# A change to a kernel

A Trainium2 kernel in raw Bass. Each change is traced through the code before it is run; then its result is given, and at the end why.

## The inputs

From the reference program:

~~~python
kernel_name = 'mk_gnn_resnorm_d2_gnn_r8_903ce2'
~~~

The reference program's inputs, by name, type and shape:

~~~text
x: float32 [6250, 128]
src: int32 [106250]
dst: int32 [106250]
edge_attr_4: float32 [106250, 4]
edge_attr_8: float32 [106250, 8]
L0_gnn_w_ih: float32 [512, 128]
L0_gnn_w_hh: float32 [512, 128]
L0_gnn_b_ih: float32 [512]
L0_gnn_b_hh: float32 [512]
L0_gnn_w_lin: float32 [128, 128]
L0_gnn_b_lin: float32 [128]
L1_gnn_W_up_s: float32 [32, 32]
L1_gnn_W_up_v: float32 [32, 32]
L1_gnn_A1: float32 [8, 64]
L1_gnn_b1: float32 [64]
L1_gnn_A2: float32 [64, 64]
L1_gnn_b2: float32 [64]
L1_gnn_A3: float32 [64, 128]
L1_gnn_W_out_s: float32 [64, 32]
L1_gnn_W_out_v: float32 [64, 32]
~~~

## The kernel

This version passes the check below. Parts that the changes do not touch are left out, as marked.

~~~python
from contextlib import ExitStack
import numpy as np
import concourse.bass as bass
from concourse import mybir
F32 = mybir.dt.float32
F32R = mybir.dt.float32r
I32 = mybir.dt.int32
BF16 = mybir.dt.bfloat16
ALU = mybir.AluOpType
ACT = mybir.ActivationFunctionType
P = 128
NODES, DIM, HID = 6250, 128, 128
EDGES = 106250
STEPS = EDGES // NODES
MUL = 32
NODE_TILES = -(-NODES // P)
NODE_COLS = NODE_TILES * P
LAST_ROWS = NODES - (NODE_TILES - 1) * P
CHUNK = 512
CHUNKS = [(c, min(CHUNK, NODE_COLS - c)) for c in range(0, NODE_COLS, CHUNK)]
NCH = len(CHUNKS)
FOURS = [range(n, min(n + 4, NODE_TILES)) for n in range(0, NODE_TILES, 4)]
WORK = [(t, c) for t in range(STEPS) for c in range(NCH)]
GATES = (0, 2, 1, 3)
GROUP = 8
HALF = GROUP // 2
# ... lines 27 to 46 stand in the diff
        def sb(name, shape, dt=F32, scope=ctx):
            return scope.enter_context(nc.sbuf_tensor(name, shape, dt))
        def ps(name, shape, dt=F32, scope=ctx):
            return scope.enter_context(nc.psum_tensor(name, shape, dt))
        def sem(name):
            return ctx.enter_context(nc.semaphore(name))
        x1 = sb("x1", [P, NODE_TILES, DIM])
        dst = sb("dst", [P, EDGE_TILES])
        rel = sb("rel", [P, EDGE_TILES])
# ... lines 56 to 62 stand in the diff
        w_up = sb("w_up", [P, P])
        a1 = sb("a1", [P, GROUP * P])
# ... lines 65 to 79 stand in the diff
        def flat_view(tile):
            return tile[:].rearrange("p a n -> p (a n)")
        def flat(tile, slot):
            return tile[:, slot].rearrange("p a n -> p (a n)")
        def root(act_e, c, s_mom, s_sqrt):
            tiles = slice(FOURS[c][0], FOURS[c][-1] + 1)
            act_e.wait_ge(s_mom, c + 1)
            act_e.activation(rstd[:, tiles], moments[:, tiles, 1], ACT.Sqrt, bias=eps[:]).then_inc(s_sqrt, 1)
        def normalise(dve, residual, s_sum, s_st, s_mom, s_sqrt, s_rstd, s_norm):
            def moments_of(c):
                dve.wait_ge(s_st, c + 1)
                for n in FOURS[c]:
                    last = dve.bn_aggr(moments[:, n, :], stats[:, n, :])
                last.then_inc(s_mom, 1)
            def invert(c):
                tiles = slice(FOURS[c][0], FOURS[c][-1] + 1)
                dve.wait_ge(s_sqrt, c + 1)
                dve.reciprocal(rstd[:, tiles], rstd[:, tiles]).then_inc(s_rstd, 1)
            def stats_of(c):
                dve.wait_ge(s_sum, c + 1)
                for n in FOURS[c]:
                    last = dve.bn_stats(stats[:, n, :], x1[:, n, :])
                last.then_inc(s_st, 1)
            def scale_rows(c):
                dve.wait_ge(s_rstd, c + 1)
                for n in FOURS[c]:
                    last = dve.tensor_scalar(x1[:, n, :], x1[:, n, :], moments[:, n, 0:1], rstd[:, n:n + 1],
                                             ALU.subtract, ALU.mult)
                last.then_inc(s_norm, 1)
            n = len(FOURS)
            for c in range(n + 2):
# ... lines 111 to 113 left out
                    moments_of(c - 1)
                if c >= 2:
                    invert(c - 2)
                if c < n:
                    stats_of(c)
# ... lines 119 to 126 stand in the diff
            x_t = cell
            in_rows = rows.rearrange("p s j n -> p (s j) n")
            w_ih = act[:, 0, 0, :]
            inside, inside2 = (act[:, 1].rearrange("p g n -> p (g n)")[:, i:i + EDGE_TILES] for i in (0, 1024))
            seq_index = sb("seq_index", [P, NODE_TILES * STEPS], I32, scope=scope)
            lin_t = sb("lin_t", [P, 2, CHUNK], scope=scope)
            dst_int = flat_view(lin_t).bitcast(I32)[:, 0:EDGE_TILES]
# ... lines 134 to 136 left out
            w_hi = sb("w_hi", [P, 4 * HID], F32R, scope=scope)
            w_lo = sb("w_lo", [P, 4 * HID], F32R, scope=scope)
            lin_hi = sb("lin_hi", [P, P], F32R, scope=scope)
            lin_lo = sb("lin_lo", [P, P], F32R, scope=scope)
            h_hi = sb("h_hi", [P, NODE_COLS], F32R, scope=scope)
# ... lines 142 to 145 left out
            s_wts, s_idx, s_rest = sem("s_wts"), sem("s_idx"), sem("s_rest")
            s_xt = [sem(f"s_xt{i}") for i in range(5)]
            s_in, s_sumb, s_set, s_hi_x, s_lo_x = (sem(n) for n in ("s_in", "s_sumb", "s_set", "s_hi_x", "s_lo_x"))
# ... lines 149 to 158 left out
            def copy_row(engine, n, copy):
# ... lines 160 to 162 left out
                copy(in_rows[:, n % 8, :], banks[n % 8][:]).then_inc(s_row[n % 2], 1)
            with nc.Block() as block:
                @block.sync
                def _(sp):
                    sp.dma_start(w_ih, t["w_ih"]).then_inc(s_wts, 16)
                    for i in range(len(parts)):
                        sp.dma_start(x_t[:, part_cols(i)], t["x_t"][:, part_cols(i)]).then_inc(s_xt[i], 16)
                    sp.dma_start(dst_int, t["dst"]).then_inc(s_const, 16)
                    sp.dma_start(base_row[:], t["base_row"]).then_inc(s_const, 16)
                    for tile, name in ((w_hh, "w_hh"), (w_lin[:], "w_lin"), (ident[:], "ident"),
                                       (seq_index[:], "seq_index"), (bias2[:], "bias2")):
                        sp.dma_start(tile, t[name]).then_inc(s_idx, 16)
                    for n in range(NODE_TILES):
                        sp.wait_ge(s_row[n % 2], n // 2 + 1)
                        sp.dma_start(t["gates"][n * P:(n + 1) * P, :], in_rows[:, n % 8, :]).then_inc(s_store[n % 8], 16)
                    for i in range(8):
                        sp.wait_ge(s_store[i], 16 * len(range(i, NODE_TILES, 8)))
# ... lines 180 to 187 stand in the diff
                    for i, part in enumerate(parts):
                        pe.wait_ge(s_lo_x, i + 2)
                        for n in map(int, part):
                            if n >= 8:
                                pe.wait_ge(s_row[n % 2], n // 2 - 3)
                            nodes = slice(n * P, (n + 1) * P)
                            for x, w in ((h_lo, w_hi), (h_hi, w_lo), (h_hi, w_hi)):
                                last = pe.matmul(banks[n % 8][:], x[:, nodes], w[:], start=(x is h_lo),
                                                 stop=(x is h_hi and w is w_hi))
                            last.then_inc(s_in, 1)
                    pe.wait_ge(s_set, 1)
                    pe.wait_ge(s_row[1], NODE_TILES // 2)
                    pe.wait_ge(s_prep, 5)
                    pe.matmul(banks[7][0:1, 0:1], count[:], ones[:, 0:1], start=True, stop=True).then_inc(s_count, 1)
                @block.scalar
                def _(act_e):
                    def high(i):
                        act_e.wait_ge(s_xt[i], 16)
                        act_e.activation(h_hi[:, part_cols(i)], x_t[:, part_cols(i)], ACT.Copy).then_inc(s_hi_x, 1)
# ... lines 207 to 215 left out
                def _(dve):
                    def low(i):
# ... lines 218 to 224 left out
                    low(0)
                    low(1)
                    def as_number():
                        dve.wait_ge(s_const, 32)
                        dve.tensor_copy(dst[:], dst_int).then_inc(s_prep, 1)
                    def relative():
                        dve.wait_ge(s_prep, 1)
                        dve.tensor_tensor(rel[:], dst[:], base_row[:], ALU.subtract).then_inc(s_prep, 1)
                    def not_before():
                        dve.wait_ge(s_prep, 2)
# ... lines 235 to 241 stand in the diff
                        dve.tensor_reduce(count[:], inside2, mybir.AxisListType.X, ALU.add).then_inc(s_prep, 1)
                    def high_weights():
                        dve.wait_ge(s_idx, 16 * 5)
                        dve.tensor_tensor(bias2[:, 0:4], bias2[:, 0:4], bias2[:, 4:8], ALU.add)
# ... lines 246 to 250 left out
                    for i, part in enumerate(parts):
                        for n in map(int, part):
                            if n % 2 == 0:
                                copy_row(dve, n, dve.tensor_copy)
                                if n >= NODE_TILES // 4 and besides:
                                    besides.pop(0)()
                            if n == part[0] + 1 and i + 2 < len(parts):
                                low(i + 2)
# ... lines 259 to 261 left out
                    dve.tensor_scalar(missed[:], banks[7][0:1, 0:1], float(EDGES), float(ROUNDS - 1),
                                      ALU.is_lt, ALU.mult).then_inc(s_prep, 1)
                    dve.wait_ge(s_prep, 6)
                    dve.tensor_scalar(rounds_word[:], missed[:], 1.0, None, ALU.add).then_inc(s_prep, 1)
                    dve.wait_ge(s_prep, 7)
            with nc.Block() as block:
# ... lines 268 to 274 stand in the diff
                    large += [(attr[:, k, :], t["attr4"][:, k * EDGE_TILES:(k + 1) * EDGE_TILES]) for k in range(4)]
                    loads = small + large
                    for i, (tile, source) in enumerate(loads):
                        sp.wait_ge(s_act, 8 * (i + 1))
                        sp.dma_start(tile, source).then_inc(s_rest, 16)
                    sp.wait_ge(s_rest, 16 * len(loads))
                @block.gpsimd
                def _(pool):
                    pool.wait_ge(s_idx, 64)
                    for k, (step, c) in enumerate(WORK):
# ... lines 285 to 288 left out
                        c0, width = CHUNKS[c]
                        for j in range(width // P):
                            col = (c0 // P + j) * STEPS + step
# ... lines 292 to 296 left out
                def _(pe):
                    landed = [0] * 4
                    pe.wait_ge(s_idx, 64)
                    for k, (step, c) in enumerate(WORK):
                        c0, width = CHUNKS[c]
# ... lines 302 to 305 left out
                        for q, gate in enumerate(GATES):
                            bank, cols = banks[4 * (k % 2) + q], slice(gate * HID, (gate + 1) * HID)
                            for j in range(width // P):
                                last = pe.matmul(bank[:, j * P:(j + 1) * P], rows[:, k % 4, j, cols], ident[:],
                                                 is_transpose=True, start=(j == 0), stop=False,
                                                 skip_group_check=True)
# ... lines 312 to 317 left out
                        for q, gate in enumerate(GATES):
                            bank, cols = banks[4 * (k % 2) + q], slice(gate * HID, (gate + 1) * HID)
# ... lines 320 to 349 left out
                def _(dve):
                    def hidden_product(k):
                        width = CHUNKS[WORK[k][1]][1]
# ... lines 353 to 355 left out
                    def hidden_hi(k):
                        c0, width = CHUNKS[WORK[k][1]]
                        dve.wait_ge(s_new, k + 1)
                        dve.tensor_copy(h_hi[:, c0:c0 + width], act[:, k % 2, 3, 0:width]).then_inc(s_hi, 1)
                    def hidden_lo(k):
                        c0, width = CHUNKS[WORK[k][1]]
# ... lines 362 to 367 left out
                    for k, (step, c) in enumerate(WORK):
                        c0, width = CHUNKS[c]
                        here = cell[:, c0:c0 + width]
# ... lines 371 to 379 left out
                        if step:
                            dve.wait_ge(s_act, 4 * k + 3)
                            dve.tensor_tensor(gates[:, 1], gates[:, 1], here, ALU.mult).then_inc(s_fc, 1)
                        if k:
                            hidden_hi(k - 1)
                        if step:
                            dve.wait_ge(s_ig, n)
                            dve.wait_ge(s_fc, n)
                            dve.tensor_tensor(here, gates[:, 0], gates[:, 1], ALU.add).then_inc(s_cell, 1)
# ... lines 389 to 393 left out
                    hidden_lo(len(WORK) - 1)
            x1t = tanh_c[:].rearrange("p a (b d) -> p a b d", d=P)
            s_po, s_sum, s_st, s_mom, s_sqrt, s_rstd, s_norm = (sem(n) for n in (
                "s_po", "s_sum", "s_st", "s_mom", "s_sqrt", "s_rstd", "s_norm"))
# ... lines 398 to 408 stand in the diff
                    def linear(c):
                        if c >= 2:
                            pe.wait_ge(s_lin, c - 1)
                        width, c0 = P * len(FOURS[c]), P * FOURS[c][0]
                        for w, h in ((lin_lo, h_hi), (lin_hi, h_lo), (lin_hi, h_hi)):
                            last = pe.matmul(banks[c % 2][:, 0:width], w[:], h[:, c0:c0 + width], start=(w is lin_lo),
                                             stop=(w is lin_hi and h is h_hi))
                        last.then_inc(s_po, 1)
                    def turn_back(c):
# ... lines 418 to 420 left out
                        for j in range(len(FOURS[c])):
                            cols = slice(j * P, (j + 1) * P)
                            last = pe.transpose(banks[6 + c % 2][:, cols], lin_t[:, c % 2, cols], ident[:])
                        last.then_inc(s_back, 1)
                    def turn(c):
                        pe.wait_ge(s_norm, c + 1)
                        if c >= 2:
                            pe.wait_ge(s_x1c, c - 1)
                        for j, n in enumerate(FOURS[c]):
                            last = pe.transpose(banks[2 + c % 2][:, j * P:(j + 1) * P], x1[:, n, :], ident[:])
                        last.then_inc(s_x1t, 1)
                    def project(c):
                        pe.wait_ge(s_x1c, c + 1)
                        if c >= 2:
                            pe.wait_ge(s_up, c - 1)
                        for j, n in enumerate(FOURS[c]):
                            last = pe.matmul(banks[4 + c % 2][:, j * P:(j + 1) * P], x1t[:, c % 2, j, :], w_up[:],
                                             start=True, stop=True)
                        last.then_inc(s_upp, 1)
# ... lines 440 to 449 left out
                def _(dve):
                    def residual(c):
                        tiles = FOURS[c]
                        here = x1[:, tiles[0]:tiles[-1] + 1, :]
# ... lines 454 to 458 left out
                def _(act_e):
                    def copy_linear(c):
                        width = P * len(FOURS[c])
# ... lines 462 to 466 left out
                    def copy_turned(c):
                        width = P * len(FOURS[c])
                        act_e.wait_ge(s_x1t, c + 1)
                        if c >= 2:
                            act_e.wait_ge(s_upp, c - 1)
                        act_e.activation(flat(x1t, c % 2)[:, 0:width], banks[2 + c % 2][:, 0:width],
                                         ACT.Copy).then_inc(s_x1c, 1)
                    def copy_projected(c):
                        width = P * len(FOURS[c])
                        act_e.wait_ge(s_upp, c + 1)
                        if c >= 2:
                            act_e.wait_ge(s_table[c % 2], 16 * (c // 2))
                        act_e.activation(flat(up, c % 2)[:, 0:width], banks[4 + c % 2][:, 0:width], ACT.Copy,
                                         scale=float(1 / np.sqrt(np.float32(MUL)))).then_inc(s_up, 1)
                    for c in range(len(FOURS) + 5):
                        if c < len(FOURS):
                            copy_linear(c)
                        if 2 <= c < len(FOURS) + 2:
                            root(act_e, c - 2, s_mom, s_sqrt)
                        if 4 <= c < len(FOURS) + 4:
                            copy_turned(c - 4)
                        if 5 <= c:
# ... lines 489 to 519 stand in the diff
                @block.sync
                def _(sp):
                    for s in range(EDGE_TILES // SUPER):
                        if s >= 2:
                            sp.wait_ge(e_p1, GROUP * (s - 1))
                        sp.dma_start(feats[:, s % 2, :], t["attr8"][s]).then_inc(e_feats[s % 2], 16)
                @block.gpsimd
                def _(pool):
                    for hg in range(NHALF):
                        if hg >= 4:
                            pool.wait_ge(e_msg, hg - 3)
                        for j in range(HALF):
                            tile = hg * HALF + j
                            pool.indirect_dma_start(
                                out=sender[:, hg % 4, j, :], out_offset=None, in_=t["table"],
                                in_offset=bass.IndirectOffsetOnAxis(ap=src_index[:, tile:tile + 1], axis=0),
                            ).then_inc(e_gather[hg % 4], 16)
                @block.tensor
                def _(pe):
# ... lines 539 to 548 left out
                    def mlp2(g):
                        if g >= NGROUP:
                            return
                        pe.wait_ge(e_h1, g + 1)
                        if g:
                            pe.wait_ge(e_h2, g)
                        pe.matmul(p2_bank[:], a2[:], h1[:, g % 2, :], start=True, stop=True).then_inc(e_p2, 1)
                    def mlp3(hg):
                        if hg >= NHALF:
                            return
                        g, half = divmod(hg, 2)
                        if half == 0:
                            pe.wait_ge(e_h2, g + 1)
                        if hg >= 3:
                            pe.wait_ge(e_msg, hg - 2)
                        for j in range(HALF):
                            channels = slice(64 * half, 64 * half + 64)
                            last = pe.matmul(weight_bank[hg % 3][:, j * P:(j + 1) * P],
                                             h2[channels, g % 2, j * P:(j + 1) * P],
# ... lines 568 to 596 stand in the diff
                        if g >= 1:
                            mlp2(g - 1)
                    for hg in range(2):
                        mlp3(hg)
                    for g in range(NGROUP):
                        mlp1(g + 3)
                        mlp2(g + 2)
                        for half in range(2):
                            mlp3(2 * g + 2 + half)
                            sum_receivers(2 * g + half)
                @block.scalar
                def _(act_e):
                    def silu1(g):
                        if g >= NGROUP:
                            return
                        act_e.wait_ge(e_p1, g + 1)
                        if g >= 2:
                            act_e.wait_ge(e_p2, g - 1)
                        act_e.activation(h1[:, g % 2, :], p1_bank[:], ACT.Silu, bias=b12[:, 0:1]).then_inc(e_h1, 1)
                    def silu2(g):
                        if g >= NGROUP:
                            return
                        act_e.wait_ge(e_p2, g + 1)
# ... lines 620 to 644 stand in the diff
                    dve.tensor_tensor(rel[:], dst[:], base_row[:], ALU.subtract).then_inc(e_rel, 1)
                    dve.wait_ge(e_rel, 1)
                    def selections(hg):
                        if hg >= NHALF:
# ... lines 649 to 713 stand in the diff
                def _(pool):
                    with pool.If(rounds > 1):
# ... lines 716 to 752 stand in the diff
                for c, tiles in enumerate(FOURS):
                    sp.wait_ge(f_norm, c + 1)
                    whole = [n for n in tiles if n < NODE_TILES - 1]
                    if whole:
                        sp.dma_start(t["out"][whole[0] * P:(whole[-1] + 1) * P, :].rearrange("(a p) d -> p a d", p=P),
                                     x1[:, whole[0]:whole[-1] + 1, :]).then_inc(f_out, 16)
                full = NODE_TILES - 1
                sp.dma_start(t["out"][full * P:NODES, :], x1[0:LAST_ROWS, full, :]).then_inc(f_out, 16)
                sp.wait_ge(f_out, 16 * (1 + -(-full // 4)))
def lay_out(i):
    a = {}
    pad = NODE_COLS - NODES
    a["x_nodes"] = np.pad(i["x"], ((0, pad), (0, 0))).reshape(NODE_TILES, P, DIM).transpose(1, 0, 2)
    a["x_nodes"] = a["x_nodes"].reshape(P, NODE_TILES * DIM)
# ... lines 767 to 779 left out
    a["bias2"] = np.concatenate([i["L0_gnn_b_ih"].reshape(4, HID), i["L0_gnn_b_hh"].reshape(4, HID)]).T
    a["w_lin"] = i["L0_gnn_w_lin"].T
    a["b_lin"] = i["L0_gnn_b_lin"].reshape(HID, 1)
    up = np.zeros((P, P), np.float32)
    up[0:MUL, 0:MUL] = i["L1_gnn_W_up_s"]
    for k in range(3):
        up[MUL + k::3, MUL * (k + 1):MUL * (k + 2)] = i["L1_gnn_W_up_v"]
    a["w_up"] = up
    a1 = np.zeros((P, GROUP, 2, 64), np.float32)
    a2 = np.zeros((P, P), np.float32)
    for b in range(GROUP):
        for r in range(2):
            a1[16 * b + 8 * r:16 * b + 8 * r + 8, b, r] = i["L1_gnn_A1"]
    for r in range(2):
# ... lines 794 to 814 stand in the diff
    from concourse.bass_utils import run_bass_kernel_spmd
    arrays = lay_out({k: np.asarray(v) for k, v in inputs.items()})
    nc = bacc.Bacc("TRN2", target_bir_lowering=False, num_devices=1)
    t = {k: nc.dram_tensor(k + "_in", v.shape, mybir.dt.from_np(v.dtype), kind="ExternalInput").ap()
# ... lines 819 to 825 stand in the diff
    return result.results[0]["out"]
~~~

## The check

Each version is built for the chip and then run in the instruction-level simulator with its race detector on. The run must end, and the outputs must be finite and agree with the reference within bounds. A version can fail by a data race, a semaphore race, a deadlock, NaN or inf, wrong values, a read of memory that it has not written, or a refusal by the build. The simulator fills memory that was never written with NaN and refuses most reads of bytes that still belong to an earlier tile.

## Change 1, to the kernel above

~~~diff
--- before.py
+++ after.py
@@ -27,20 +27,26 @@
 SUPER = 64
 EDGE_TILES = -(-(-(-EDGES // P)) // SUPER) * SUPER
 NGROUP = EDGE_TILES // GROUP
-WIN = 80
-ROUNDS = -(-NODES // WIN)
-TURN = ROUNDS * WIN
+NHALF = 2 * NGROUP
+QUAD = 32
+ROUNDS = NODE_TILES
+TURN = NODE_COLS
 FAR = 1 << 24
-DVE_FACTORS = 2
-PAIR = (4, 6, 7)
-def window_bases():
+MSG = 2 * P
+def window_starts():
     centre = (np.arange(EDGE_TILES) + 0.5) * P * NODES / EDGES
-    base = np.clip(np.rint(centre - WIN / 2), 0, None).astype(int)
-    width = max(base[g * GROUP + GROUP - 1] - base[g * GROUP] for g in range(NGROUP)) + WIN
-    width += width % 2
-    base = np.minimum(base, TURN - width)
-    return base, width
-BASE, GWIDTH = window_bases()
+    return np.clip(np.rint((centre - P / 2) / QUAD), 0, (TURN - P) // QUAD).astype(int)
+START = window_starts()
+WINDOWS = [np.flatnonzero(START == g) for g in np.unique(START)]
+NWIN = len(WINDOWS)
+FIRST = {int(w[0]): i for i, w in enumerate(WINDOWS)}
+LAST = {int(w[-1]): i for i, w in enumerate(WINDOWS)}
+WINDOW_OF = {int(tile): i for i, w in enumerate(WINDOWS) for tile in w}
+RING = 4 * (P // QUAD + 1)
+def ring_place(hg):
+    turn = START[hg * HALF:(hg + 1) * HALF] % (P // QUAD)
+    ring = np.repeat(np.arange(P // QUAD + 1) % (P // QUAD), 4)
+    return next(i for i in range(RING - HALF + 1) if (ring[i:i + HALF] == turn).all())
 def build(nc, t):
     ctx = ExitStack()
     with ctx:
@@ -56,7 +62,6 @@
         base_row = sb("base_row", [P, EDGE_TILES])
         src_index = sb("src_index", [P, EDGE_TILES], I32)
         attr = sb("attr", [P, 4, EDGE_TILES])
-        node_iota = sb("node_iota", [P, WIN])
         ones = sb("ones", [P, P])
         ident = sb("ident", [P, P])
         eps = sb("eps", [P, 1])
@@ -65,15 +70,18 @@
         a2 = sb("a2", [P, P])
         a3 = sb("a3", [P, P])
         b12 = sb("b12", [P, 2])
-        w_out = sb("w_out", [P, 3 * P])
+        w_out = sb("w_out", [P, MSG])
         w_lin = sb("w_lin", [P, P])
         b_lin = sb("b_lin", [P, 1])
         rounds_word = sb("rounds_word", [1, 1], I32)
-        zeros = sb("zeros", [P, 3 * GWIDTH], BF16)
         stats = sb("stats", [P, NODE_TILES, 6])
         moments = sb("moments", [P, NODE_TILES, 2])
         rstd = sb("rstd", [P, NODE_TILES])
-        acc = sb("acc", [P, 3, max(TURN, NODE_COLS, 12 * CHUNK)])
+        pool_cols = 4 * 4 * 4 * HID + 8 * CHUNK
+        shared = sb("shared", [P, NODE_COLS + pool_cols])
+        acc = shared[:, 0:NODE_TILES * MSG].rearrange("p (n f) -> p n f", f=MSG)
+        ring_flat = shared[:, NODE_TILES * MSG:NODE_TILES * MSG + RING * P]
+        patterns = ring_flat.rearrange("p (r n) -> p r n", n=P)
         banks = [ps(f"bank{i}", [P, 512]) for i in range(8)]
         s_const = sem("s_const")
         s_wait = [sem(f"s_gather{i}") for i in range(4)]
@@ -119,8 +127,8 @@
                 if c >= 2:
                     scale_rows(c - 2)
         with ExitStack() as scope:
-            cell = acc[:, 0, :]
-            pool_of = acc[:, 1:3, :].rearrange("p a n -> p (a n)")
+            cell = shared[:, 0:NODE_COLS]
+            pool_of = shared[:, NODE_COLS:NODE_COLS + pool_cols]
             rows_cols = 4 * 4 * 4 * HID
             rows = pool_of[:, 0:rows_cols].rearrange("p (s j n) -> p s j n", s=4, j=4)
             act = pool_of[:, rows_cols:rows_cols + 8 * CHUNK].rearrange("p (s g n) -> p s g n", s=2, g=4)
@@ -180,8 +188,7 @@
                 @block.gpsimd
                 def _(pool):
                     pool.memset(ones[:], 1.0)
-                    pool.memset(eps[:], 1e-5)
-                    pool.memset(zeros[:], 0.0).then_inc(s_set, 1)
+                    pool.memset(eps[:], 1e-5).then_inc(s_set, 1)
                     pool.wait_ge(s_set, 1)
                 @block.tensor
                 def _(pe):
@@ -235,7 +242,7 @@
                         dve.tensor_scalar(inside, rel[:], 0.0, None, ALU.is_ge).then_inc(s_prep, 1)
                     def not_after():
                         dve.wait_ge(s_prep, 3)
-                        dve.scalar_tensor_tensor(inside2, rel[:], float(WIN), inside, ALU.is_lt,
+                        dve.scalar_tensor_tensor(inside2, rel[:], float(P), inside, ALU.is_lt,
                                                  ALU.mult).then_inc(s_prep, 1)
                     def per_partition():
                         dve.wait_ge(s_prep, 4)
@@ -268,7 +275,7 @@
                 @block.sync
                 def _(sp):
                     small = [(tile[:], t[name]) for tile, name in (
-                        (node_iota, "node_iota"), (src_index, "src"), (w_up, "w_up"), (a1, "a1"), (a2, "a2"),
+                        (src_index, "src"), (w_up, "w_up"), (a1, "a1"), (a2, "a2"),
                         (a3, "a3"), (b12, "b12"), (w_out, "w_out"), (b_lin, "b_lin"))]
                     large = [(x1[:, tiles[0]:tiles[-1] + 1, :].rearrange("p a d -> p (a d)"),
                               t["x_nodes"][:, tiles[0] * DIM:(tiles[-1] + 1) * DIM]) for tiles in FOURS]
@@ -398,11 +405,11 @@
             s_lin, s_back = sem("s_lin"), sem("s_back")
             s_x1t, s_x1c, s_upp, s_up = (sem(n) for n in ("s_x1t", "s_x1c", "s_upp", "s_up"))
             s_table = [sem(f"s_table{i}") for i in range(2)]
-            s_zero = sem("s_zero")
+            s_zero, s_ring = sem("s_zero"), sem("s_ring")
             with nc.Block() as block:
                 @block.gpsimd
                 def _(pool):
-                    pool.memset(acc[:].rearrange("p a b -> p (a b)"), 0.0).then_inc(s_zero, 1)
+                    pool.memset(shared[:, 0:NODE_TILES * MSG], 0.0).then_inc(s_zero, 1)
                     pool.wait_ge(s_zero, 1)
                 @block.tensor
                 def _(pe):
@@ -489,31 +496,34 @@
                             copy_projected(c - 5)
                 @block.sync
                 def _(sp):
+                    sp.dma_start(ring_flat, t["patterns"]).then_inc(s_ring, 16)
                     for c, tiles in enumerate(FOURS):
                         sp.wait_ge(s_up, c + 1)
                         sp.dma_start(t["table"][tiles[0] * P:(tiles[-1] + 1) * P, :].rearrange("(a p) d -> p a d", p=P),
                                      up[:, c % 2, 0:len(tiles), :]).then_inc(s_table[c % 2], 16)
                     for i in range(2):
                         sp.wait_ge(s_table[i], 16 * len(range(i, len(FOURS), 2)))
+                    sp.wait_ge(s_ring, 16)
         feats = sb("feats", [P, 2, 512])
         h1 = sb("h1", [P, 2, 512])
         h2 = sb("h2", [P, 2, 512])
         sender = sb("sender", [P, 4, HALF, P])
-        msg = sb("msg", [P, 2, HALF, 9, MUL])
-        select = sb("select", [P, 2, HALF, 4, WIN])
-        match = sb("match", [P, 2, HALF, WIN])
+        msg = sb("msg", [P, 2, HALF, 8, MUL])
+        scaled = sb("scaled", [P, 2, HALF, 2, MUL])
+        by_side = sb("by_side", [P, 2, HALF, 3, MUL])
+        plain = sb("plain", [P, 2, HALF, 2, MUL])
+        select = sb("select", [P, 2, HALF, P])
         wrap = sb("wrap", [P, EDGE_TILES])
         e_rel, e_turn = sem("e_rel"), sem("e_turn")
         e_feats = [sem("e_feats0"), sem("e_feats1")]
         e_gather = [sem(f"e_gather{i}") for i in range(4)]
-        e_p1, e_h1, e_p2, e_h2, e_w = (sem(n) for n in ("e_p1", "e_h1", "e_p2", "e_h2", "e_w"))
-        e_match, e_sel, e_sel2, e_msg, e_half, e_group, e_acc = (
-            sem(n) for n in ("e_match", "e_sel", "e_sel2", "e_msg", "e_half", "e_group", "e_acc"))
-        e_sems = [e_rel, e_turn, *e_feats, *e_gather, e_p1, e_h1, e_p2, e_h2, e_w,
-                  e_match, e_sel, e_sel2, e_msg, e_half, e_group, e_acc]
+        e_p1, e_h1, e_p2, e_h2, e_w, e_scaled = (sem(n) for n in ("e_p1", "e_h1", "e_p2", "e_h2", "e_w", "e_scaled"))
+        e_sel, e_msg, e_half, e_acc = (sem(n) for n in ("e_sel", "e_msg", "e_half", "e_acc"))
+        e_side, e_plain, e_sum = (sem(n) for n in ("e_side", "e_plain", "e_sum"))
+        e_sems = [e_rel, e_turn, *e_feats, *e_gather, e_p1, e_h1, e_p2, e_h2, e_w, e_scaled,
+                  e_sel, e_msg, e_half, e_acc, e_side, e_plain, e_sum]
         p1_bank, p2_bank = banks[0], banks[1]
-        weight_bank, acc_bank = banks[2:5], banks[5:7]
-        NHALF = 2 * NGROUP
+        weight_bank, acc_bank = banks[2:5], banks[5:8]
         rounds = nc.values_load(rounds_word[0:1, 0:1], min_val=1, max_val=ROUNDS)
         with nc.Fori(0, rounds):
             with nc.Block() as block:
@@ -568,29 +578,16 @@
                                              a3[channels, :], start=True, stop=True)
                         last.then_inc(e_w, 1)
                     def sum_receivers(hg):
-                        g, half = divmod(hg, 2)
-                        bank = acc_bank[g % 2]
-                        if half == 0:
-                            if g >= 2:
-                                pe.wait_ge(e_acc, g - 1)
-                            pe.matmul(bank[:, 0:3 * GWIDTH], zeros[:, 0:P], zeros[:], start=True, stop=False,
-                                      skip_group_check=True)
                         pe.wait_ge(e_sel, hg + 1)
-                        pe.wait_ge(e_sel2, hg + 1)
                         pe.wait_ge(e_msg, hg + 1)
                         for j in range(HALF):
                             tile = hg * HALF + j
-                            off = int(BASE[tile] - BASE[g * GROUP])
-                            m = msg[:, hg % 2, j]
-                            sel = select[:, hg % 2, j]
-                            pe.matmul(bank[:, off:off + WIN], m[:, 0:4, :], sel[:, 0, :],
-                                      start=False, stop=False, skip_group_check=True)
-                            for i in range(3):
-                                lo = GWIDTH * (1 + i // 2) + off
-                                last = pe.matmul(bank[64 * (i % 2):64 * (i % 2) + 64, lo:lo + WIN],
-                                                 m[:, PAIR[i]:PAIR[i] + 2, :], sel[:, i + 1, :],
-                                                 start=False, stop=(half == 1 and j == HALF - 1 and i == 2),
-                                                 skip_group_check=True)
+                            i = WINDOW_OF[tile]
+                            if tile in FIRST and i >= 3:
+                                pe.wait_ge(e_acc, i - 2)
+                            last = pe.matmul(acc_bank[i % 3][:, 0:MSG], select[:, hg % 2, j, :],
+                                             msg[:, hg % 2, j].rearrange("p k u -> p (k u)"),
+                                             start=(tile in FIRST), stop=(tile in LAST))
                         last.then_inc(e_half, 1)
                     for g in range(3):
                         mlp1(g)
@@ -620,25 +617,25 @@
                         if g >= 2:
                             act_e.wait_ge(e_w, 2 * (g - 1))
                         act_e.activation(h2[:, g % 2, :], p2_bank[:], ACT.Silu, bias=b12[:, 1:2]).then_inc(e_h2, 1)
-                    def selections(hg):
-                        act_e.wait_ge(e_match, hg + 1)
+                    def by_scalar_attr(hg):
+                        act_e.wait_ge(e_w, hg + 1)
                         if hg >= 2:
-                            act_e.wait_ge(e_half, hg - 1)
+                            act_e.wait_ge(e_msg, hg - 1)
                         for j in range(HALF):
                             tile = hg * HALF + j
-                            for k in range(DVE_FACTORS, 4):
-                                last = act_e.activation(select[:, hg % 2, j, k, :], match[:, hg % 2, j], ACT.Copy,
-                                                        scale=attr[:, k, tile:tile + 1])
-                        last.then_inc(e_sel2, 1)
+                            last = act_e.activation(scaled[:, hg % 2, j].rearrange("p v u -> p (v u)"),
+                                                    weight_bank[hg % 3][:, j * P:j * P + 2 * MUL], ACT.Copy,
+                                                    scale=attr[:, 0, tile:tile + 1])
+                        last.then_inc(e_scaled, 1)
                     for g in range(2):
                         silu1(g)
                     silu2(0)
                     silu1(2)
                     silu2(1)
                     for g in range(NGROUP):
-                        selections(2 * g)
+                        by_scalar_attr(2 * g)
                         silu1(g + 3)
-                        selections(2 * g + 1)
+                        by_scalar_attr(2 * g + 1)
                         silu2(g + 2)
                 @block.vector
                 def _(dve):
@@ -649,65 +646,72 @@
                             return
                         if hg >= 2:
                             dve.wait_ge(e_half, hg - 1)
-                            dve.wait_ge(e_sel2, hg - 1)
-                        tiles = slice(hg * HALF, hg * HALF + HALF)
-                        full = [P, HALF, WIN]
-                        dve.tensor_tensor(match[:, hg % 2], node_iota[:].rearrange("p (a n) -> p a n", a=1).to_broadcast(full),
-                                          rel[:, tiles].rearrange("p (j n) -> p j n", n=1).to_broadcast(full),
-                                          ALU.is_equal).then_inc(e_match, 1)
-                        dve.wait_ge(e_match, hg + 1)
-                        for k in range(DVE_FACTORS):
-                            last = dve.tensor_tensor(
-                                select[:, hg % 2, :, k, :], match[:, hg % 2],
-                                attr[:, k, tiles].rearrange("p (j n) -> p j n", n=1).to_broadcast(full), ALU.mult)
-                        last.then_inc(e_sel, 1)
+                        at = ring_place(hg)
+                        dve.tensor_tensor(select[:, hg % 2], patterns[:, at:at + HALF, :],
+                                          rel[:, hg * HALF:(hg + 1) * HALF].rearrange("p (j n) -> p j n", n=1)
+                                          .to_broadcast([P, HALF, P]), ALU.is_equal).then_inc(e_sel, 1)
                     def messages(hg):
+                        tiles = slice(hg * HALF, (hg + 1) * HALF)
+                        side = attr[:, 1:4, tiles].rearrange("p k (j n) -> p j k n", n=1).to_broadcast([P, HALF, 3, MUL])
+                        m, mine, one = msg[:, hg % 2], by_side[:, hg % 2], plain[:, hg % 2]
+                        w = weight_bank[hg % 3][:].rearrange("p (j v u) -> p j v u", j=HALF, v=4)
+                        wy = scaled[:, hg % 2]
+                        row = sender[:, hg % 4].rearrange("p j (k u) -> p j k u", k=4)
+                        three, single = [P, HALF, 3, MUL], [P, HALF, 1, MUL]
+                        dve.wait_ge(e_gather[hg % 4], 16 * HALF * (hg // 4 + 1))
+                        dve.tensor_tensor(mine, row[:, :, 1:4, :], side, ALU.mult).then_inc(e_side, 1)
                         dve.wait_ge(e_w, hg + 1)
-                        dve.wait_ge(e_gather[hg % 4], 16 * HALF * (hg // 4 + 1))
-                        m = msg[:, hg % 2]
-                        w = weight_bank[hg % 3][:].rearrange("p (j v u) -> p j v u", j=HALF, v=4)
-                        row = sender[:, hg % 4].rearrange("p j (k u) -> p j k u", k=4)
-                        dve.tensor_tensor(m[:, :, 0, :], row[:, :, 0, :], w[:, :, 0, :], ALU.mult)
-                        dve.tensor_tensor(m[:, :, 5:8:2, :], row[:, :, 0:1, :].to_broadcast([P, HALF, 2, MUL]),
-                                          w[:, :, 1:2, :].to_broadcast([P, HALF, 2, MUL]), ALU.mult)
-                        dve.tensor_tensor(m[:, :, 1:4, :], row[:, :, 1:4, :],
-                                          w[:, :, 2:3, :].to_broadcast([P, HALF, 3, MUL]), ALU.mult)
-                        last = dve.tensor_tensor(m[:, :, 4:9:2, :], row[:, :, 1:4, :],
-                                                 w[:, :, 3:4, :].to_broadcast([P, HALF, 3, MUL]), ALU.mult)
-                        last.then_inc(e_msg, 1)
-                    def add_group(g):
-                        dve.wait_ge(e_half, 2 * g + 2)
-                        if g:
-                            dve.wait_ge(e_group, g)
-                        at = int(BASE[g * GROUP])
-                        dve.tensor_tensor(acc[:, 0:2, at:at + GWIDTH], acc[:, 0:2, at:at + GWIDTH],
-                                          acc_bank[g % 2][:, 0:2 * GWIDTH].rearrange("p (a n) -> p a n", a=2),
-                                          ALU.add).then_inc(e_group, 1)
-                        dve.tensor_tensor(acc[0:64, 2, at:at + GWIDTH], acc[0:64, 2, at:at + GWIDTH],
-                                          acc_bank[g % 2][0:64, 2 * GWIDTH:3 * GWIDTH], ALU.add).then_inc(e_acc, 1)
-                        dve.wait_ge(e_acc, g + 1)
+                        dve.tensor_tensor(one[:, :, 0], row[:, :, 0], w[:, :, 2], ALU.mult).then_inc(e_plain, 1)
+                        dve.wait_ge(e_side, hg + 1)
+                        dve.tensor_tensor(one[:, :, 1], mine[:, :, 0], mine[:, :, 1], ALU.add).then_inc(e_sum, 1)
+                        dve.wait_ge(e_scaled, hg + 1)
+                        dve.tensor_tensor(m[:, :, 0], row[:, :, 0], wy[:, :, 0], ALU.mult)
+                        dve.wait_ge(e_sum, 2 * hg + 1)
+                        dve.tensor_tensor(one[:, :, 1], one[:, :, 1], mine[:, :, 2], ALU.add).then_inc(e_sum, 1)
+                        dve.tensor_tensor(m[:, :, 1:4], row[:, :, 1:4, :], wy[:, :, 1:2, :].to_broadcast(three), ALU.mult)
+                        dve.wait_ge(e_plain, hg + 1)
+                        dve.tensor_tensor(m[:, :, 4:7], one[:, :, 0:1, :].to_broadcast(three), side, ALU.mult)
+                        dve.wait_ge(e_sum, 2 * hg + 2)
+                        dve.tensor_tensor(m[:, :, 7], one[:, :, 1], w[:, :, 3], ALU.mult).then_inc(e_msg, 1)
+                    def add_window(i):
+                        start = QUAD * int(START[WINDOWS[i][0]])
+                        block, turn = divmod(start, P)
+                        dve.wait_ge(e_half, int(WINDOWS[i][-1]) // HALF + 1)
+                        if i:
+                            dve.wait_ge(e_acc, i)
+                        pieces = {0: [(0, P, 0)], 32: [(32, 64, 0), (64, P, 0), (0, 32, 1)],
+                                  64: [(64, P, 0), (0, 64, 1)], 96: [(96, P, 0), (0, 64, 1), (64, 96, 1)]}[turn]
+                        for low, high, after in pieces:
+                            here = acc[low:high, block + after, :]
+                            last = dve.tensor_tensor(here, here, acc_bank[i % 3][low:high, 0:MSG], ALU.add)
+                        last.then_inc(e_acc, 1)
                     selections(0)
+                    done = 0
                     for hg in range(NHALF):
                         messages(hg)
                         selections(hg + 1)
-                        if hg % 2 == 0 and hg:
-                            add_group(hg // 2 - 1)
-                    add_group(NGROUP - 1)
-                    dve.tensor_scalar(dst[:], dst[:], -float(WIN), None, ALU.add).then_inc(e_rel, 1)
+                        while done < NWIN and WINDOWS[done][-1] < hg * HALF:
+                            add_window(done)
+                            done += 1
+                    for i in range(done, NWIN):
+                        add_window(i)
+                    dve.tensor_scalar(dst[:], dst[:], -float(P), None, ALU.add).then_inc(e_rel, 1)
                     dve.wait_ge(e_rel, 2)
                     dve.tensor_scalar(wrap[:], dst[:], 0.0, float(TURN), ALU.is_lt, ALU.mult).then_inc(e_rel, 1)
                     dve.wait_ge(e_rel, 3)
                     dve.tensor_tensor(dst[:], dst[:], wrap[:], ALU.add).then_inc(e_rel, 1)
                     dve.wait_ge(e_rel, 4)
+                    dve.wait_ge(e_acc, NWIN)
             with nc.Block() as block:
                 @block.sync
                 def _(sp):
-                    turned = t["turned"].rearrange("(p a) n -> p a n", p=P)
+                    sums = shared[:, 0:NODE_TILES * MSG]
+                    turned = t["turned"]
                     with sp.If(rounds > 1):
-                        sp.dma_start(turned, acc[:, :, 0:TURN]).then_inc(e_turn, 16)
+                        sp.dma_start(turned, sums).then_inc(e_turn, 16)
                         sp.wait_ge(e_turn, 16)
-                        sp.dma_start(acc[:, :, 0:TURN - WIN], turned[:, :, WIN:TURN]).then_inc(e_turn, 16)
-                        sp.dma_start(acc[:, :, TURN - WIN:TURN], turned[:, :, 0:WIN]).then_inc(e_turn, 16)
+                        sp.dma_start(sums[:, 0:(NODE_TILES - 1) * MSG], turned[:, MSG:]).then_inc(e_turn, 16)
+                        sp.dma_start(sums[:, (NODE_TILES - 1) * MSG:], turned[:, 0:MSG]).then_inc(e_turn, 16)
                         sp.wait_ge(e_turn, 48)
             with nc.Block() as block:
                 @block.gpsimd
@@ -716,37 +720,71 @@
                         pool.dma_reset(range(e_gather[0].num, e_gather[3].num + 1))
                         for s in e_sems:
                             pool.sem_clear(s)
-        f_po, f_sum, f_mom, f_sqrt, f_rstd, f_norm, f_st, f_out, f_w = (sem(n) for n in (
-            "f_po", "f_sum", "f_mom", "f_sqrt", "f_rstd", "f_norm", "f_st", "f_out", "f_w"))
+        sums_t = sb("sums_t", [P, 2, 2, CHUNK])
+        f_po, f_sum, f_mom, f_sqrt, f_rstd, f_norm, f_st, f_out, f_w, f_turn, f_low, f_high = (sem(n) for n in (
+            "f_po", "f_sum", "f_mom", "f_sqrt", "f_rstd", "f_norm", "f_st", "f_out", "f_w", "f_turn", "f_low", "f_high"))
         scale = float(1 / np.sqrt(np.float32(2 * MUL))) / 10.0
         with nc.Block() as block:
             @block.tensor
             def _(pe):
-                pe.wait_ge(f_w, 3)
-                for c, tiles in enumerate(FOURS):
-                    if c >= 4:
-                        pe.wait_ge(f_sum, c - 3)
-                    for j, n in enumerate(tiles):
-                        out, nodes = banks[c % 4][:, j * P:(j + 1) * P], slice(n * P, (n + 1) * P)
-                        pe.matmul(out, acc[:, 0, nodes], w_out[:, 0:P], start=True, stop=False)
-                        pe.matmul(out, acc[:, 1, nodes], w_out[:, P:2 * P], start=False, stop=False)
-                        last = pe.matmul(out, acc[0:64, 2, nodes], w_out[0:64, 2 * P:3 * P], start=False, stop=True)
+                def turn(c):
+                    if c >= 2:
+                        pe.wait_ge(f_low, c - 1)
+                        pe.wait_ge(f_high, c - 1)
+                    for h in range(2):
+                        for j, n in enumerate(FOURS[c]):
+                            last = pe.transpose(banks[2 * (c % 2) + h][:, j * P:(j + 1) * P],
+                                                acc[:, n, h * P:(h + 1) * P], ident[:])
+                    last.then_inc(f_turn, 1)
+                def project(c):
+                    pe.wait_ge(f_low, c + 1)
+                    pe.wait_ge(f_high, c + 1)
+                    if c >= 2:
+                        pe.wait_ge(f_sum, c - 1)
+                    for j in range(len(FOURS[c])):
+                        out, cols = banks[4 + c % 2][:, j * P:(j + 1) * P], slice(j * P, (j + 1) * P)
+                        pe.matmul(out, sums_t[:, c % 2, 0, cols], w_out[:, 0:P], start=True, stop=False)
+                        last = pe.matmul(out, sums_t[:, c % 2, 1, cols], w_out[:, P:2 * P], start=False, stop=True)
                     last.then_inc(f_po, 1)
+                turn(0)
+                pe.wait_ge(f_w, 1)
+                for c in range(len(FOURS)):
+                    if c + 1 < len(FOURS):
+                        turn(c + 1)
+                    project(c)
             @block.vector
             def _(dve):
-                for row, col in ((0, P), (64, P), (MUL, 2 * P)):
-                    view = w_out[row:row + MUL, col:col + P]
-                    dve.tensor_scalar(view, view, float(1 / np.sqrt(np.float32(3))), None, ALU.mult).then_inc(f_w, 1)
+                def copy_high(c):
+                    width = P * len(FOURS[c])
+                    dve.wait_ge(f_turn, c + 1)
+                    if c >= 2:
+                        dve.wait_ge(f_po, c - 1)
+                    dve.tensor_copy(sums_t[:, c % 2, 1, 0:width], banks[2 * (c % 2) + 1][:, 0:width]).then_inc(f_high, 1)
                 def residual(c):
                     tiles = FOURS[c]
                     here = x1[:, tiles[0]:tiles[-1] + 1, :].rearrange("p a d -> p (a d)")
+                    if c + 1 < len(FOURS):
+                        copy_high(c + 1)
                     dve.wait_ge(f_po, c + 1)
-                    dve.scalar_tensor_tensor(here, banks[c % 4][:, 0:P * len(tiles)], scale, here,
+                    dve.scalar_tensor_tensor(here, banks[4 + c % 2][:, 0:P * len(tiles)], scale, here,
                                              ALU.mult, ALU.add).then_inc(f_sum, 1)
+                view = w_out[3 * MUL:P, P:2 * P]
+                dve.tensor_scalar(view, view, float(1 / np.sqrt(np.float32(3))), None, ALU.mult).then_inc(f_w, 1)
+                copy_high(0)
                 normalise(dve, residual, f_sum, f_st, f_mom, f_sqrt, f_rstd, f_norm)
             @block.scalar
             def _(act_e):
+                def copy_low(c):
+                    width = P * len(FOURS[c])
+                    act_e.wait_ge(f_turn, c + 1)
+                    if c >= 2:
+                        act_e.wait_ge(f_po, c - 1)
+                    act_e.activation(sums_t[:, c % 2, 0, 0:width], banks[2 * (c % 2)][:, 0:width],
+                                     ACT.Copy).then_inc(f_low, 1)
+                copy_low(0)
                 for c in range(len(FOURS)):
+                    if c + 1 < len(FOURS):
+                        copy_low(c + 1)
                     root(act_e, c, f_mom, f_sqrt)
             @block.sync
             def _(sp):
@@ -794,21 +832,22 @@
         a2[64 * r:64 * r + 64, 64 * r:64 * r + 64] = i["L1_gnn_A2"]
     a["a1"] = a1.reshape(P, GROUP * P)
     a["a2"] = a2
-    a["a3"] = np.concatenate([i["L1_gnn_A3"], i["L1_gnn_A3"]])
+    a3 = i["L1_gnn_A3"].reshape(64, 4, MUL)[:, [0, 2, 1, 3]].reshape(64, P)
+    a["a3"] = np.concatenate([a3, a3])
     a["b12"] = np.stack([np.concatenate([i["L1_gnn_b1"]] * 2), np.concatenate([i["L1_gnn_b2"]] * 2)], axis=1)
     ws, wv = i["L1_gnn_W_out_s"], i["L1_gnn_W_out_v"]
-    w = np.zeros((3, P, P), np.float32)
+    w = np.zeros((2, P, P), np.float32)
     w[0, 0:MUL, 0:MUL] = ws[0:MUL]
+    w[1, 3 * MUL:P, 0:MUL] = ws[MUL:]
     for k in range(3):
         cols = slice(MUL + k, P, 3)
         w[0, MUL * (k + 1):MUL * (k + 2), cols] = wv[MUL:]
-        s3, v1 = (64 * k, 64 * k + MUL) if k < 2 else (MUL, 0)
-        w[1 + k // 2, s3:s3 + MUL, 0:MUL] = ws[MUL:]
-        w[1 + k // 2, v1:v1 + MUL, cols] = wv[0:MUL]
-    a["w_out"] = w.transpose(1, 0, 2).reshape(P, 3 * P)
+        w[1, MUL * k:MUL * (k + 1), cols] = wv[0:MUL]
+    a["w_out"] = w.transpose(1, 0, 2).reshape(P, MSG)
     a["ident"] = np.eye(P, dtype=np.float32)
-    a["base_row"] = np.broadcast_to(BASE.astype(np.float32), (P, EDGE_TILES))
-    a["node_iota"] = np.broadcast_to(np.arange(WIN, dtype=np.float32), (P, WIN))
+    a["base_row"] = np.broadcast_to((QUAD * START).astype(np.float32), (P, EDGE_TILES))
+    turns = np.repeat(QUAD * np.arange(P // QUAD + 1), 4)[:, None]
+    a["patterns"] = np.broadcast_to(((np.arange(P)[None, :] - turns) % P).astype(np.float32).reshape(RING * P), (P, RING * P))
     return {k: np.ascontiguousarray(v) for k, v in a.items()}
 def kernel(**inputs):
     import concourse.bacc as bacc
@@ -819,7 +858,7 @@
          for k, v in arrays.items()}
     t["table"] = nc.dram_tensor("table", (NODE_COLS, P), F32, kind="Internal").ap()
     t["gates"] = nc.dram_tensor("gates", (NODE_COLS, 4 * HID), F32, kind="Internal").ap()
-    t["turned"] = nc.dram_tensor("turned", (3 * P, TURN), F32, kind="Internal").ap()
+    t["turned"] = nc.dram_tensor("turned", (P, NODE_TILES * MSG), F32, kind="Internal").ap()
     t["out"] = nc.dram_tensor("out", (NODES, DIM), F32, kind="ExternalOutput").ap()
     build(nc, t)
     result = run_bass_kernel_spmd(nc, [{k + "_in": v for k, v in arrays.items()}], core_ids=[0])
~~~

### Trace

1. Hunks in order.
- Constants: `QUAD=32`, `MSG=256`, `ROUNDS=49`, `TURN=6272`, `START`, `WINDOWS`, `FIRST`, `LAST`, `RING=20`, `ring_place`.
- Buffers: `node_iota` and `zeros` go, `w_out` is [P,256], `acc` and `patterns` are views of `shared`.
- LSTM scope: `cell` and `pool_of` are views of `shared`.
- First block: `s_set` moves to the `eps` memset; the inside test uses P.
- Loads: one small load fewer.
- Linear block: memset of `shared[:, 0:12544]`, `s_ring`, pattern DMA.
- Edge loop: `scaled`, `by_side`, `plain`, one `select`, `acc_bank = banks[5:8]`, new semaphores, new `sum_receivers`, `by_scalar_attr`, `messages`, `add_window`.
- Rotation through `turned`.
- Final block: `sums_t`, banks 0-5, `f_turn`, `f_low`, `f_high`.
- Host: `a3`, `w_out`, `base_row`, `patterns`, `turned`.

2. `shared` layout. NODE_COLS is 49*128 = 6272 and pool_cols is 8192+4096 = 12288, 18560 in all. `acc` takes 12544, the ring 2560, ending at 15104, inside. In the linear block the old memset covered all of `acc`, so no reader lived there. The new memset 0:12544 and the DMA 12544:15104 are disjoint, and `sp.wait_ge(s_ring, 16)` closes the DMA before the block ends.

3. Space. Persistent buffers shrink. After the scope, `msg`+`match`+`select` were 5504 floats and the new edge buffers are 2048+512+768+512+1024 = 4864; `sums_t` adds 2048. Everything after the scope is about 5120+4864+832+2048 = 12864 floats. The earlier scope holds `seq_index` 833, `lin_t` 1024, weights 1280 and two node-wide halves of 6272 (only `h_hi`'s size is printed), so the peak plausibly stays there and it shrank.

4. First block. Is `ones` ready for PE? Its memset precedes that of `eps` on the Pool queue, and the increment is on the later one. Each Q7 core serves its own partitions in order, and completion needs all eight, so `s_set` = 1 covers both.

5. Windows. A tile advances 128*6250/106250 = 7.529 nodes, 4/17 of QUAD, so interior runs of START are 4 or 5 tiles; the first is longer by the clip at 0, the last by the clip at 192. Four consecutive tiles hold at most two adjacent values. The ring is 0,0,0,0,1,1,1,1,2,2,2,2,3,3,3,3,0,0,0,0: every split, 3 to 0 included, is found and `next` never runs dry.

6. Rotation in a window. The pattern is `(n - 32*turn) % 128`, so bank partition n holds node start + ((n-32*turn)%128). For turn 32, partitions 32..127 belong to `block` and 0..31 to the next; the pieces say so. Turns 64 and 96 agree. Pieces start at 0, 32, 64 or 96 on both operands. The last start 6144 is block 48 with turn 0, so block 49 is never named.

7. PSUM accumulation. Each window has its own bank, `start` only on its first tile; three banks rotate. Window 3 waits `e_acc` >= 1, the add of window 0. Only one group is open in a bank, so no cleared bits harm another. `add_window` waits `e_half` of the half-group with its last tile, and TensorE completes in order.

8. Can `e_acc` lock? For a half-group hg, a first tile of window i is at most 4hg+3, and window i-3 ends at or before 4hg+3-9 = 4hg-6. It is added by the DVE iteration hg-1, whose `e_half` need is at most hg-1. PE has no need of a later DVE trip. Closed.

9. Message slots. `selections(hg)` waits `e_half` >= hg-1 and runs before `messages(hg)`, so both `select` and `msg` slots are free. `scaled` is written after `e_msg` >= hg-1, its last reader being in messages(hg-2). `mlp3(hg+3)` waits `e_msg` >= hg+1, and messages(hg) waited `e_scaled`, so ACT's read of the weight bank is ordered as well.

10. Vector dependences. `mine` is guarded by `e_side`; `one[:,:,0]` by `e_plain`; `one[:,:,1]` by `e_sum` 2hg+1, then 2hg+2. For hg=0 these are 1 and 2, for 100: 201 and 202, for 207: 415 and 416. All match two increments a trip. Each instruction has at most one PSUM input, as the Trainium skill's PSUM page demands.

11. ACT and DVE on one bank? After `e_w`, ACT reads columns 0:64 of each tile from `weight_bank[hg%3]`, and DVE reads `w[:, :, 2]` of the same bank before its `e_scaled` wait. Nothing orders them. The PSUM page says reads against reads in one bank and quadrant collide on the chip. Both are reads of a finished product, so no value depends on order; a detector pairing writes with other accesses has nothing to report. Whether the simulator's check also counts read pairs is not shown. This remains the open risk.

12. ACT order. `by_scalar_attr(2g)` needs mlp3(2g), from PE trip g-1 (or the prologue), and messages(2g-2). `silu1(g+3)` needs mlp1(g+3), after sum(2g-1), which needs messages(2g-1) and `scaled` of 2g-1, already issued. `silu2(g+2)` needs mlp2(g+2), whose needs `e_h1` >= g+3 and `e_h2` >= g+2 come from ACT trip g-1. The printed waits give no cycle; mlp1's own waits are left out.

13. Algebra. `a3` order [0,2,1,3] gives w0 and old w2 the scalar attribute, old w1 the vector attributes in slots 4:7, and old w3 the dot product in slot 7. `w_out` rows match: `ws[0:MUL]`, `wv[MUL:]`, then `wv[0:MUL]` and `ws[MUL:]` at 96. The 1/sqrt(3) hits partitions 96:128, columns 128:256 only, as the old three views did for the same term.

14. Rounds. If more than one, dst falls by 128, wraps at 6272, and `acc` shifts by one 256-column block; 49 rounds restore it. `e_turn` reaches 48, and the new semaphores are all in `e_sems`.

15. Final block. turn(2) waits `f_low`, `f_high` >= 1; copy(2) waits `f_po` >= 1; project(2) waits `f_sum` >= 1. PE: turn(c+1) then project(c). DVE issues copy_high(c+1) before waiting `f_po` c+1; turn(c+1) needs only copies of c-1. ACT issues copy_low(c+1) before root(c), which needs moments that follow residual(c) and possibly residual(c+1); project(c+1) needs exactly that copy. The order within `normalise` is partly left out, but either order closes. Low and high copies read different banks. The last trip has one tile, width 128 everywhere.

16. Weighing. Values, slots and counts close. The riskiest new access is DVE's `w[:, :, 2]` beside ACT's read in the same bank; it is harmless in value, and the overwrite is closed by `pe.wait_ge(e_msg, hg - 2)`. The forecast is a pass, with a bank conflict on that pair as the alternative.

Verdict before the run: it passes the check (chance of passing: 69 in 100).

### Result

The version failed with a data race.

~~~text
PsumBankConflict: PSUM bank conflict (core 0): Activation READ(bank2) and the earlier DVE READ(bank2) both use PSUM bank 2, partitions 0-31, and nothing orders them: the earlier instruction is DVE instruction #1521 and engine Activation is only synchronized with DVE instructions through #1517.
Prior Instruction I-24200 : DVE TensorTensor wait:S[e_w]>=1 out=[dt.float32@plain_set:[[512, 128], [64, 4], [1, 32]]] in=[dt.float32@sender_set:[[2048, 128], [128, 4], [1, 32]], dt.float32@bank2_set+64:[[512, 128], [128, 4], [1, 32]]] op=AluOpType.mult  update:S[e_plain]++1
Current Instruction I-22338 : ACT Activation wait:S[e_w]>=1 out=[dt.float32@scaled_set:[[512, 128], [1, 64]]] in=[dt.float32@bank2_set:[[512, 128], [1, 64]], 0, dt.float32@attr_set:[[3328, 128], [1, 1]], 0] func=ActivationFunctionType.Copy 
~~~

## Trying a fix

Step 11 found this pair: `scaled` is ACT's read of bank2, `update:S[e_plain]++1` marks DVE's `w[:, :, 2]` read, and both carry only `wait:S[e_w]>=1`. The check counts read pairs. DVE's `e_scaled` wait must precede its first `w` read.

~~~diff
--- before.py
+++ after.py
@@ -662,8 +662,8 @@
                         dve.tensor_tensor(mine, row[:, :, 1:4, :], side, ALU.mult).then_inc(e_side, 1)
                         dve.wait_ge(e_w, hg + 1)
+                        dve.wait_ge(e_scaled, hg + 1)
                         dve.tensor_tensor(one[:, :, 0], row[:, :, 0], w[:, :, 2], ALU.mult).then_inc(e_plain, 1)
                         dve.wait_ge(e_side, hg + 1)
                         dve.tensor_tensor(one[:, :, 1], mine[:, :, 0], mine[:, :, 1], ALU.add).then_inc(e_sum, 1)
-                        dve.wait_ge(e_scaled, hg + 1)
                         dve.tensor_tensor(m[:, :, 0], row[:, :, 0], wy[:, :, 0], ALU.mult)
                         dve.wait_ge(e_sum, 2 * hg + 1)
~~~

Both DVE reads of the weight bank now follow ACT's four reads of it. The next ACT read of that bank follows `mlp3(hg + 3)`, which waits for `e_msg` of this trip. The wait only moves earlier, and ACT's `by_scalar_attr(hg)` needs `e_msg` of trip hg-2 at most, so no cycle appears and no count changes. The remaining risk is a later fault in the window adds or the final block, whose printed waits close. Chance of passing: 88 in 100.

The patched version passed the check.

The pass confirms that `e_scaled` before the first `w` read removes the reported pair and that no later fault stops this check. The patched version was not run on a chip. The patch cures the fault. The `w[:, :, 2]` product now waits for ACT's scaling, as the bank requires. The first `e_sum` add waits for it too, though that add reads no PSUM and could stand before the wait. The `e_w` wait left above it is now implied.

## Why change 1 failed

The rule comes from the check's message and from the Trainium skill's PSUM page: two engines in one bank × quadrant at the same time collide, reads against reads and disjoint columns included. Before the change no ACT instruction read a weight bank. ACT scaled `match` from SBUF, so DVE was that bank's one reader. A chip would be harmed where the reads overlap: the page measured ScalarE-read with VectorE-read raising `PSUM_COLLISION` on 20/20 executes, with mostly wrong data returned.

The trace in hindsight. Step 11 found the exact pair and wrote "Nothing orders them", then dismissed it: "Both are reads of a finished product, so no value depends on order". It leaned on a detector that pairs only writes with other accesses, while leaving open whether read pairs count too. The page it cited says that colliding readers mostly get wrong data, so the claim about values was false for a chip. Step 16 named a bank conflict on that pair as the alternative, but repeated the error with "harmless in value". The two equal `e_w` waits, with `e_scaled` placed after the `w[:, :, 2]` read, were enough to decide.

Step 9 says messages(hg) waited `e_scaled`, "so ACT's read of the weight bank is ordered as well". That holds against PE's later overwrite, which is what the step asks about. It does not cover DVE's `w[:, :, 2]` read, which stood before that wait.

To carry over. When a change makes a second engine access a PSUM bank that another engine uses, check that every access of the one is ordered, directly or through other engines, against those of the other in that bank and quadrant, reads against reads included. A shared wait on the producing matmul does not order two readers, and disjoint columns do not help.
